# A change to a kernel

A Trainium2 kernel in raw Bass. Each change is traced through the code before it is run; then its result is given, and at the end why.

## The kernel

This version passes the check below. Parts that the changes do not touch are left out, as marked.

~~~python
from collections import namedtuple
from contextlib import ExitStack
import concourse.bass as bass
from concourse import mybir
F32 = mybir.dt.float32
F32R = mybir.dt.float32r
BF16 = mybir.dt.bfloat16
I32 = mybir.dt.int32
U32 = mybir.dt.uint32
ALU = mybir.AluOpType
ACT = mybir.ActivationFunctionType
AX = mybir.AxisListType
P = 128
HEADS = 16
EPS = 1e-5
def due(n):
    return not isinstance(n, int) or n > 0
def at(step, i, count, first=0):
    if first <= i < count:
        step(i)
def build(nc, x, ctx_in, wqT, bq, wkT, bk, wvT, bv, woT, bo, gateT, ebias, w1, w2, w3, out):
    B, S, D = x.shape
    K = ctx_in.shape[1]
    DH = D // HEADS
    E, _, HID = w1.shape
    T = B * S
    SCALE = float(DH) ** -0.5
    QUADS, PAIRS, HALVES = B // 4, B // 2, 2 * B
    HC = (HID + P - 1) // P
    CHUNK = [min(P, HID - c * P) for c in range(HC)]
    EARLY = QUADS * 3 // 4
    PART = EARLY, QUADS - EARLY
    T_OF = [4 * S * n for n in PART]
# ... lines 34 to 39 stand in the diff
    VW = 32
    B_Q = HEADS
    assert S == P and D == P and HEADS == 16 and DH == 8 and B % 4 == 0
    xs_dram = [nc.dram_tensor(f"expert_rows{i}", [E * n + SPARE, ROW], F32, kind="Internal").ap()
               for i, n in enumerate(CAP)]
    qk_dram = nc.dram_tensor("head_rows", [2, P, 4 * P + 4 * K], F32, kind="Internal").ap()
# ... lines 46 to 51 stand in the diff
        def ps(name, shape, dt=F32):
            return stack.enter_context(nc.psum_tensor(name, shape, dt))
        names = iter(range(10 ** 6))
        def sem(name):
            return stack.enter_context(nc.semaphore(name))
        wq_s, wk_s, wv_s, wo_s = (sb(n, [P, D]) for n in ("wq_s", "wk_s", "wv_s", "wo_s"))
        gate_s = sb("gate_s", [P, E])
        bq_s, bk_s, bqs_s = sb("bq_s", [P, 1]), sb("bk_s", [P, 1]), sb("bqs_s", [P, 1])
        bv_s, bo_b, bo_sum, eb_b = sb("bv_s", [P, 1]), sb("bo_b", [P, D]), sb("bo_sum", [P, D]), sb("eb_b", [P, E])
# ... lines 61 to 64 left out
        ident = sb("ident", [P, P])
        before = sb("before", [P, P], BF16)
# ... lines 67 to 81 left out
        qs, ks = sb("qs", [P, 3, 4, 2, 2, P], F32R), sb("ks", [P, 3, 4, 2 * K], F32R)
        v1 = sb("v1", [P, 8 * HEADS * VW])
# ... lines 84 to 86 left out
        rden, on, onT = sb("rden", [P, 16, 2]), sb("on", [P, 2, D]), sb("onT", [P, 2 * P])
        xn2, xn2T = sb("xn2", [P, 2, 4, D]), sb("xn2T", [P, 4 * P])
        lmax, ex, esum, rsum = sb("lmax", [P, 4]), sb("ex", [P, 4, E]), sb("esum", [P, 4]), sb("rsum", [P, 4])
        prb, biased = sb("prb", [P, 4, E]), sb("biased", [P, 4, E])
        top, topi = sb("top", [P, 4, 8]), sb("topi", [P, 4, 8], U32)
        chosen = sb("chosen", [P, 2, 5, 2, E], BF16)
        gate_w, gates = sb("gate_w", [P, 4, 2, E]), sb("gates", [P, 2, 4, 2])
        row_of = sb("row_of", [P, 2, 5, E])
# ... lines 95 to 112 stand in the diff
        free += 2 * HID
        hidT = v1[:, free:free + 2 * HC * P].rearrange("p (h c t) -> p h c t", h=2, c=HC)
# ... lines 115 to 122 stand in the diff
        hT_b, y_b = m_a, u_b
        def xT_b(t):
            return score_b[:, 1, t * P:t * P + P] if t < 2 else turned_b[:, 1, 0:P] if t == 2 else m_c[:, 0:P]
        weights, ffn_weights, consts = sem("weights"), sem("ffn_weights"), sem("consts")
        late_weights, cleared_q, cleared_v = sem("late_weights"), sem("cleared_q"), sem("cleared_v")
        ready, bo_p, bo_ready = (sem(n) for n in ("ready", "bo_p", "bo_ready"))
        spare_r, linked = sem("spare_r"), sem("linked")
        weights_h, weights_l = sem("weights_h"), sem("weights_l")
        piece_in = [sem(f"piece_in{n}") for n in range(2)]
        ATTENTION = ("stats1 var1 eps1 mean1 rstd1 shift1 xn xbo T T_e qk qh ql kh kl v v_e S max mT nm_e ST exp PV "
                     "U back rden on onT onT_e O x2 stats2 var2 eps2 mean2 rstd2 shift2 xn2 xn2T xn2T_e logits "
                     "lmax lsub ex esum rsum prb biased top topi chosen gate_w gates pos row_of place_w places "
                     "rows placed").split()
        c = namedtuple("Attention", ATTENTION)(*[sem("a_" + n) for n in ATTENTION])
        x_in, c_in = [sem(f"x_in{n}") for n in range(3)], [sem(f"c_in{n}") for n in range(3)]
        qk_out, nm_out, nm_in = sem("qk_out"), sem("nm_out"), sem("nm_in")
# ... lines 139 to 148 stand in the diff
        block = stack.enter_context(nc.Block())
        N_WEIGHTS, N_LATE, N_CONSTS, N_READY = 7, 5, 18, 3
        PIECES = 2 * E
        STACK_Q, STACK_K = 16 * 6, 16 * 3
# ... lines 153 to 156 left out
        def tile(step, t):
            if 0 <= t < NT:
                step(t, t % 4)
# ... lines 160 to 164 left out
        def settled(eng):
            eng.nop(nofuse=True)
        @block.sync
        def _(eng):
# ... lines 169 to 184 left out
            def stack_q(p):
                eng.wait_ge(qk_out, 16 * (p + 1))
                if due(4 * p - 8): eng.wait_ge(c.ST, 4 * p - 8)
# ... lines 188 to 193 left out
            def stack_k(p):
                eng.wait_ge(qk_out, 16 * (p + 1))
                eng.wait_ge(consts, N_CONSTS)
                if due(4 * p - 8): eng.wait_ge(c.ST, 4 * p - 8)
# ... lines 198 to 205 left out
            def stack_maxima(p):
                eng.wait_ge(nm_out, 16 * (p + 1))
                if due(4 * p - 8): eng.wait_ge(c.ST, 4 * p - 8)
# ... lines 209 to 216 left out
            for dst, src in ((wq_s, wqT), (wk_s, wkT), (wv_s, wvT)):
                eng.dma_start(dst[:, :], src).then_inc(weights, 16)
# ... lines 219 to 225 left out
            for dst, src in ((bo_b, bo), (eb_b, ebias)):
                n = src.shape[0]
                eng.dma_start(dst[:, :], src.rearrange("(a n) -> a n", a=1).broadcast_to((P, n))).then_inc(late_weights, 16)
            def later(n):
# ... lines 230 to 234 left out
                if 5 <= n < 5 + E - 1:
                    if n == 5:
                        eng.wait_ge(pad_rows, 2)
                    for i in range(2):
                        r = E * CAP[i] + (n - 5) * P
                        eng.dma_start(xs_dram[i][r:r + P, :], padding[:, :]).then_inc(spare_r, 16)
            for n in range(-6, QUADS + 6):
# ... lines 242 to 255 left out
                at(load_piece, n + 3, QUADS)
                later(n)
            end_rows = [eng.alloc_register(f"end_row{e}") for e in range(E)]
            def pad_ends(i):
                eng.wait_ge(ended, i + 1)
                eng.load(end_rows, ends[0:1, i, :])
# ... lines 262 to 281 stand in the diff
            def y_load(n):
                q, i = n % YB, n >= EARLY
                if n < YB: eng.wait_ge(c.ST, HALVES)
                if due(n - YB + 1): eng.wait_ge(total, n - YB + 1)
                first = (n - EARLY * i) * LG
# ... lines 287 to 303 stand in the diff
        @block.gpsimd
        def _(eng):
            made = [0]
            def const(ins):
                ins.then_inc(consts, 1)
                made[0] += 1
                eng.wait_ge(consts, made[0])
            const(eng.memset(minus_half[:, :], -0.5))
            const(eng.memset(ident[:, :], 0.0))
            const(eng.affine_select(out=ident[:, :], in_=ident[:, :], compare_op=ALU.not_equal, fill=1.0,
                                    base=0, pattern=[[-1, P]], channel_multiplier=1))
            const(eng.memset(before[:, :], 1.0))
            const(eng.affine_select(out=before[:, :], in_=before[:, :], compare_op=ALU.is_gt, fill=0.0,
                                    base=0, pattern=[[1, P]], channel_multiplier=-1))
            const(eng.memset(ones[:, :], 1.0))
            const(eng.iota(iota_e[:, :], [[1, E]], base=0, channel_multiplier=0,
                           allow_small_or_imprecise_dtypes=True))
            for i in range(2):
                const(eng.iota(region_less[:, i, :], [[CAP[i], E]], base=1 - P, channel_multiplier=0,
                               allow_small_or_imprecise_dtypes=True))
            const(eng.memset(upto_e[:, :, :], 1.0))
            const(eng.affine_select(out=upto_e[:, :, :], in_=upto_e[:, :, :], compare_op=ALU.is_ge, fill=0.0,
                                    base=0, pattern=[[1, E], [-1, E]], channel_multiplier=0))
            for i, dst in enumerate((row_of[:, 1, 4, :], second_row[:, :])):
# ... lines 328 to 334 stand in the diff
            assert made[0] == N_CONSTS
            eng.memset(padding[:, 0:D], 0.0).then_inc(pad_rows, 1)
            eng.memset(padding[:, D:ROW].bitcast(I32), NOWHERE).then_inc(pad_rows, 1)
            def clear_values(p):
                part = v1[:, p * 2 * HEADS * VW:(p + 1) * 2 * HEADS * VW]
                eng.memset(part, 0.0).then_inc(cleared_v, 1)
                eng.wait_ge(cleared_v, 2 * p + 1)
                settled(eng)
                eng.memset(part.rearrange("p (n w) -> p n w", w=VW)[:, :, DH:DH + 1], 1.0).then_inc(cleared_v, 1)
            def rstd(m, var, used, eps, mean, rstd_, shift, mv, ve, mn, rs, sh):
                def run(n):
# ... lines 346 to 349 left out
                    eng.tensor_scalar(ve[:, h, :], mv[:, h, :, 1], EPS, None, ALU.add).then_inc(eps, 1)
                    eng.tensor_scalar(mn[:, h, :], mv[:, h, :, 0], -1.0, None, ALU.mult).then_inc(mean, 1)
# ... lines 352 to 357 left out
                    eng.tensor_tensor(sh[:, h, :], mn[:, h, :], rs[:, h, :], ALU.mult).then_inc(shift, 1)
                return run
            def keep_input(p):
# ... lines 361 to 364 left out
                eng.tensor_tensor(x2[:, 2 * p:2 * p + 2, :], x_s[:, p % 3, :].rearrange("p (b d) -> p b d", b=2),
                                  bo_sum[:, :].unsqueeze(1).broadcast_to((P, 2, D)), ALU.add).then_inc(c.xbo, 1)
            def gated_rows(b):
# ... lines 368 to 372 left out
                eng.tensor_tensor(rows[:, h, :, 0:D], xn2[:, n % 2, u:u + 1, :].broadcast_to((P, 2, D)),
                                  gates[:, n % 2, u, :].unsqueeze(2).broadcast_to((P, 2, D)), ALU.mult).then_inc(c.rows, 1)
# ... lines 375 to 391 left out
            rstd2 = rstd(4, c.var2, c.xn2, c.eps2, c.mean2, c.rstd2, c.shift2, mv2, ve2, mn2, rs2, sh2)
            for n in range(-6, QUADS - 2):
# ... lines 394 to 397 left out
                at(scatter, 4 * n - 4, B)
                at(scatter, 4 * n - 3, B)
                at(scatter, 4 * n - 2, B)
                at(scatter, 4 * n - 1, B)
# ... lines 402 to 419 stand in the diff
                if part == 0:
                    gated_rows(b)
                else:
# ... lines 423 to 434 stand in the diff
                eng.memset(qs[:, p, :, :, :, :].bitcast(F32), 0.0).then_inc(cleared_q, 1)
            clear_queries(0)
            eng.wait_ge(weights, 16 * N_WEIGHTS)
            for dst, src in ((wq_p, wq_s), (wk_p, wk_s)):
                eng.tensor_scalar(dst[:, :].rearrange("p (h d e) -> p h e d", e=2, d=DH),
                                  src[:, :].rearrange("p (h e d) -> p h e d", e=2, d=DH),
                                  SCALE if src is wq_s else 1.0, None, ALU.mult).then_inc(ready, 1)
            eng.tensor_scalar(bqs_s[:, :], bq_s[:, :], SCALE, None, ALU.mult).then_inc(ready, 1)
            eng.wait_ge(bo_p, 1)
            eng.tensor_tensor(bo_sum[:, :], bo_b[:, :], m_c[:, 0:D], ALU.add).then_inc(bo_ready, 1)
            def stats1(b):
# ... lines 446 to 449 left out
                eng.bn_stats(st1[:, b % 4, :], x_s[:, p % 3, u * D:u * D + D]).then_inc(c.stats1, 1)
# ... lines 451 to 456 left out
            def low_q(p):
# ... lines 458 to 460 left out
                eng.scalar_tensor_tensor(out=qk[:, p % 2, QL], in0=m_a[:, 0:2 * P], scalar=bqs_s[:, 0:1],
                                         in1=qk[:, p % 2, QH], op0=ALU.add, op1=ALU.subtract).then_inc(c.ql, 1)
            def low_k(p):
# ... lines 464 to 466 left out
                eng.scalar_tensor_tensor(out=qk[:, p % 2, KL], in0=m_a[:, 2 * P:2 * P + 2 * K], scalar=bk_s[:, 0:1],
                                         in1=qk[:, p % 2, KH], op0=ALU.add, op1=ALU.subtract).then_inc(c.kl, 1)
# ... lines 469 to 480 left out
            def divide(m):
                eng.wait_ge(c.rden, m + 1)
                if due(m): eng.wait_ge(c.onT, m)
                eng.tensor_tensor(on[:, :, :].rearrange("p b (t j d) -> p (b t) j d", j=2, d=DH),
                                  o_all[:, :, 0:2 * DH + 2].rearrange("p t (j e) -> p t j e", j=2)[:, :, :, 0:DH],
                                  rden[:, :, :].unsqueeze(3).broadcast_to((P, 16, 2, DH)), ALU.mult).then_inc(c.on, 1)
            def residual(m):
                eng.wait_ge(c.O, m + 1)
                eng.wait_ge(c.xbo, m + 1)
                two = x2[:, 2 * m:2 * m + 2, :].rearrange("p b d -> p (b d)")
                eng.tensor_tensor(two, m_c[:, 0:2 * D], two, ALU.add).then_inc(c.x2, 1)
            def stats2(b):
                eng.wait_ge(c.x2, b // 2 + 1)
                if due(b - 3): eng.wait_ge(c.var2, b - 3)
                settled(eng)
                eng.bn_stats(st2[:, b % 4, :], x2[:, b, :]).then_inc(c.stats2, 1)
            def var2(b):
                n, u = b // 4, b % 4
                eng.wait_ge(c.stats2, b + 1)
                if due(n - 1): eng.wait_ge(c.shift2, n - 1)
                settled(eng)
                eng.bn_aggr(mv2[:, n % 2, u, :], st2[:, u, :]).then_inc(c.var2, 1)
# ... lines 503 to 505 left out
            def logit_max(n):
                eng.wait_ge(c.logits, n + 1)
                if due(n): eng.wait_ge(c.lsub, n)
                eng.tensor_reduce(lmax[:, :], logit, AX.X, ALU.max).then_inc(c.lmax, 1)
            def logit_shift(n):
                eng.wait_ge(c.lmax, n + 1)
                if due(n): eng.wait_ge(c.prb, n)
                eng.tensor_tensor(ex[:, :, :], logit, over_e(lmax[:, :]), ALU.subtract).then_inc(c.lsub, 1)
            def ex_sum(n):
                eng.wait_ge(c.ex, n + 1)
                if due(n): eng.wait_ge(c.rsum, n)
                eng.tensor_reduce(esum[:, :], ex[:, :, :], AX.X, ALU.add).then_inc(c.esum, 1)
            def share(n):
                eng.wait_ge(c.esum, n + 1)
                if due(n): eng.wait_ge(c.prb, n)
                eng.reciprocal(rsum[:, :], esum[:, :]).then_inc(c.rsum, 1)
            def probabilities(n):
                eng.wait_ge(c.rsum, n + 1)
                if due(n): eng.wait_ge(c.gate_w, n)
                eng.tensor_tensor(prb[:, :, :], ex[:, :, :], over_e(rsum[:, :]), ALU.mult).then_inc(c.prb, 1)
            def bias(n):
                eng.wait_ge(c.prb, n + 1)
                if due(n): eng.wait_ge(c.topi, 4 * n)
                eng.tensor_tensor(biased[:, :, :], prb[:, :, :], eb_b[:, :].unsqueeze(1).broadcast_to((P, 4, E)),
                                  ALU.add).then_inc(c.biased, 1)
            def best(b):
                eng.wait_ge(c.biased, b // 4 + 1)
                if due(b - 3): eng.wait_ge(c.topi, b - 3)
                settled(eng)
                eng.max(top[:, b % 4, :], biased[:, b % 4, :]).then_inc(c.top, 1)
            def best_index(b):
                eng.wait_ge(c.top, b + 1)
                if due(b // 4): eng.wait_ge(c.chosen, b // 4)
                settled(eng)
                eng.max_index(topi[:, b % 4, :], top[:, b % 4, :], biased[:, b % 4, :]).then_inc(c.topi, 1)
            def one_hot(n):
                eng.wait_ge(c.topi, 4 * n + 4)
                if due(n - 1): eng.wait_ge(c.pos, n - 1)
                if due(n - 1): eng.wait_ge(c.place_w, n - 1)
                eng.tensor_tensor(
                    chosen[:, n % 2, 0:4, :, :],
                    iota_e[:, :].unsqueeze(1).unsqueeze(1).broadcast_to((P, 4, 2, E)),
                    topi[:, :, 0:2].unsqueeze(3).broadcast_to((P, 4, 2, E)), ALU.is_equal).then_inc(c.chosen, 1)
            def gate_parts(n):
                eng.wait_ge(c.chosen, n + 1)
                if due(n): eng.wait_ge(c.gates, n)
                eng.tensor_tensor(gate_w[:, :, :, :], chosen[:, n % 2, 0:4, :, :],
                                  prb[:, :, :].unsqueeze(2).broadcast_to((P, 4, 2, E)), ALU.mult).then_inc(c.gate_w, 1)
            def gate_sums(n):
                eng.wait_ge(c.gate_w, n + 1)
                if due(4 * n - 4): eng.wait_ge(c.rows, 4 * n - 4)
                eng.tensor_reduce(gates[:, n % 2, :, :], gate_w[:, :, :, :], AX.X, ALU.add).then_inc(c.gates, 1)
            def rank(n):
                h = n % 2
                eng.wait_ge(c.pos, n + 1)
                if due(n): eng.wait_ge(c.row_of, n)
                if due(n - 1): eng.wait_ge(c.place_w, n - 1)
                eng.tensor_tensor(
                    row_of[:, h, :, :], m_b[:, 4 * E:9 * E].rearrange("p (b e) -> p b e", e=E),
                    (second_row[:, :] if n == EARLY else row_of[:, 1 - h, 4, :]).unsqueeze(1).broadcast_to((P, 5, E)),
                    ALU.add).then_inc(c.row_of, 1)
            def place_parts(n):
                h = n % 2
                eng.wait_ge(c.row_of, n + 1)
                if due(n): eng.wait_ge(c.places, n)
                eng.tensor_tensor(place_w[:, :, :, :], chosen[:, h, 0:4, :, :],
                                  row_of[:, h, 0:4, :].unsqueeze(2).broadcast_to((P, 4, 2, E)),
                                  ALU.mult).then_inc(c.place_w, 1)
            def place_sums(n):
                eng.wait_ge(c.place_w, n + 1)
                for h in range(2):
                    if due(n - 1): eng.wait_ge(scat[h], 64 * (n - 1))
                with nc.allow_low_precision(reason="row numbers are whole and below 2**24"):
                    eng.tensor_reduce(places[:, n % 2, :, :], place_w[:, :, :, :], AX.X, ALU.add).then_inc(c.places, 1)
# ... lines 580 to 584 left out
            def link(ins):
                ins.then_inc(linked, 1)
                made[0] += 1
                eng.wait_ge(linked, made[0])
            def sums(out, parts):
                link(eng.tensor_reduce(out, parts, AX.X, ALU.add))
# ... lines 591 to 618 stand in the diff
                at(logit_max, n - 2, QUADS)
                at(var2, 4 * n - 3, B)
                at(logit_shift, n - 2, QUADS)
                at(low_q, 2 * n + 4, PAIRS)
                at(maxima, 8 * n + 10, HALVES)
                at(ex_sum, n - 2, QUADS)
                at(low_k, 2 * n + 4, PAIRS)
                at(clear_queries, 2 * n + 5, 3)
                at(share, n - 2, QUADS)
                at(residual, 2 * n - 1, PAIRS)
# ... lines 629 to 663 left out
                at(place_sums, n - 2, QUADS)
# ... lines 665 to 669 left out
                at(residual, 2 * n, PAIRS)
                at(low_part, n + 1, QUADS)
                at(stats2, 4 * n, B)
                at(stats2, 4 * n + 1, B)
                at(maxima, 8 * n + 17, HALVES)
# ... lines 675 to 681 stand in the diff
                if due(t - 1): eng.wait_ge(f.hT, t - 1)
                eng.tensor_tensor(hid[:, h, :], h3_b[h][:, 0:HID], act[:, h, :], ALU.mult).then_inc(f.hid, 1)
            def hidden(t, q):
                h = q % 2
                eng.wait_ge(f.hT, t + 1)
                if due(t - 1): eng.wait_ge(f.y, t - 1)
                eng.tensor_copy(hidT[:, h, :, :],
                                hT_b[:, 0:HC * P].rearrange("p (c t) -> p c t", c=HC)).then_inc(f.hT_e, 1)
            def tokens_low(t, q):
                eng.wait_ge(f.xT_h, max(t + 1, 2))
                if t == 0: eng.wait_ge(qk_out, 16 * PAIRS)
                if due(t - 3): eng.wait_ge(f.h, t - 3)
                eng.tensor_tensor(xsT_l[:, q, :], xT_b(t), xsT_h[:, q, :], ALU.subtract).then_inc(f.xT_l, 1)
            def add_up(n):
                q, whole = n % YB, x2[:, n * LG:n * LG + LG, :]
                eng.wait_ge(y_in[q], (n - q) * 4 + 16)
# ... lines 698 to 742 stand in the diff
            var2(4 * n - 3)
            logit_shift(k)
            ex_sum(k)
            share(k)
            residual(2 * n - 1)
            probabilities(k)
            stats2(4 * n - 2)
            bias(k)
            denominators(2 * n)
            best(4 * k)
            stats2(4 * n - 1)
# ... lines 754 to 758 left out
            var2(4 * n - 1)
            best(4 * k + 3)
            best_index(4 * k + 1)
            best_index(4 * k + 2)
            best_index(4 * k + 3)
            one_hot(k)
            gate_parts(k)
            tile(tokens_low, 0)
            tile(tokens_low, 1)
            place(k)
            denominators(2 * n + 1)
# ... lines 770 to 785 stand in the diff
        def _(eng):
            eng.wait_ge(ready, N_READY)
            def normalise1(b):
# ... lines 789 to 791 left out
                eng.activation(xn[:, b % 4, :], x_s[:, p % 3, u * D:u * D + D], ACT.Identity,
                               bias=sh1[:, p % 2, u:u + 1], scale=rs1[:, p % 2, u:u + 1]).then_inc(c.xn, 1)
# ... lines 794 to 797 left out
            def high_q(p):
                eng.wait_ge(c.qk, p + 1)
                if due(p - 1): eng.wait_ge(qk_out, 16 * (p - 1))
                eng.activation(qk[:, p % 2, QH], m_a[:, 0:2 * P], ACT.Identity, bias=bqs_s[:, 0:1]).then_inc(c.qh, 1)
            def high_k(p):
                eng.wait_ge(c.qk, p + 1)
                if due(p - 1): eng.wait_ge(qk_out, 16 * (p - 1))
                eng.activation(qk[:, p % 2, KH], m_a[:, 2 * P:2 * P + 2 * K], ACT.Identity,
                               bias=bk_s[:, 0:1]).then_inc(c.kh, 1)
            def values(p):
                part = 2 * HEADS * VW
                eng.wait_ge(c.v, p + 1)
                eng.wait_ge(cleared_v, min(2 * p + 2, 8))
                if due(4 * p - 12): eng.wait_ge(c.PV, 4 * p - 12)
                eng.activation(
                    v1[0:K, p % 4 * part:p % 4 * part + part].rearrange("k (n w) -> k n w", w=VW)[:, :, 0:DH],
                    m_a[0:K, 0:2 * D].rearrange("k (n d) -> k n d", d=DH), ACT.Copy).then_inc(c.v_e, 1)
# ... lines 815 to 818 left out
            def exps(g):
                eng.wait_ge(c.ST, g + 1)
                if due(g - 1): eng.wait_ge(c.PV, g - 1)
                eng.activation(pT[0:K, g % 2 * 1024:g % 2 * 1024 + 1024].rearrange("k (a t) -> k a t", a=2),
                               turned_b[0:K, :, :], ACT.Exp).then_inc(c.exp, 1)
            def context(m):
                eng.wait_ge(c.PV, 4 * m + 4)
# ... lines 826 to 838 left out
            def normed(n):
                eng.wait_ge(c.xn2T, n + 1)
                if due(n): eng.wait_ge(c.logits, n)
                eng.activation(xn2T[:, :], m_b[:, :], ACT.Copy).then_inc(c.xn2T_e, 1)
            def router(n):
                eng.wait_ge(c.lsub, n + 1)
                eng.activation(ex[:, :, :], ex[:, :, :], ACT.Exp).then_inc(c.ex, 1)
# ... lines 846 to 883 left out
            def tokens_high(t, q):
                eng.wait_ge(f.xT, max(t + 1, 2))
                if t == 0: eng.wait_ge(qk_out, 16 * PAIRS)
                if due(t - 3): eng.wait_ge(f.h, t - 3)
                eng.activation(xsT_h[:, q, :], xT_b(t), ACT.Copy).then_inc(f.xT_h, 1)
            def silu(t, q):
                h = q % 2
                eng.wait_ge(f.h, t + 1)
                if due(t - 1): eng.wait_ge(f.hid, t - 1)
                eng.activation(act[:, h, :], h1_b[h][:, 0:HID], ACT.Silu).then_inc(f.act, 1)
            def result(t, q):
                eng.wait_ge(f.y, t + 1)
                if due(t - q): eng.wait_ge(tile_out[q], (t - q) * 4)
                eng.activation(y_s[:, q, :], y_b[:, 0:D], ACT.Copy).then_inc(f.y_e, 1)
            def store(n):
                eng.wait_ge(total, n + 1)
                dst = out.rearrange("b s d -> s b d")[:, n * LG:n * LG + LG, :]
                eng.dma_start(dst, x2[:, n * LG:n * LG + LG, :]).then_inc(stored[n % YB], 16)
# ... lines 902 to 908 left out
            for r in range(NT + 2):
# ... lines 910 to 915 left out
                    normalise2(4 * n + 1)
                if r == 2:
                    normalise2(4 * n + 2)
# ... lines 919 to 934 stand in the diff
                eng.wait_ge(stored[q], 16 * (QUADS // YB))
        @block.tensor
        def _(eng):
            eng.wait_ge(consts, N_CONSTS)
            eng.wait_ge(late_weights, 16 * N_LATE)
            eng.matmul(m_c[:, 0:D], bv_s[:, 0:1].broadcast_to((P, P)), wo_s[:, :],
                       start=True, stop=True).then_inc(bo_p, 1)
            eng.wait_ge(bo_ready, 1)
            def keep_clock_up(n, into=m_c):
                for _ in range(n):
                    eng.matmul(into[:, :], ones[:, :], ones[:, 0:1].broadcast_to((P, 512)), start=True, stop=True)
# ... lines 946 to 984 left out
            def turn_maxima(p):
# ... lines 986 to 989 left out
                eng.transpose(m_c[0:2 * HEADS, 0:P], nm[:, p % 2, :], ident[:, :]).then_inc(c.mT, 1)
            def turned_scores(g):
# ... lines 992 to 1002 left out
                ins.then_inc(c.ST, 1)
            def mix(g):
# ... lines 1005 to 1017 left out
                ins.then_inc(c.PV, 1)
            def turn_back(m):
# ... lines 1020 to 1023 left out
                else:
                    if due((m - 3) // 2): eng.wait_ge(c.row_of, (m - 3) // 2)
# ... lines 1026 to 1028 left out
            def turn_normed(n):
                eng.wait_ge(c.xn2, 4 * n + 4)
                eng.wait_ge(c.on, min(2 * n + 4, PAIRS))
                if due(n): eng.wait_ge(c.row_of, n)
# ... lines 1033 to 1041 left out
            def ranks(n):
                eng.wait_ge(c.chosen, n + 1)
                eng.wait_ge(c.on, min(2 * n + 5, PAIRS))
                picked = chosen[:, n % 2, :, :, :]
                for k in range(2):
                    eng.matmul(m_b[:, 4 * E:9 * E], before[:, :], picked[:, :, k, :], start=(k == 0), stop=False)
                for b in range(4):
                    for k in range(2):
                        ins = eng.matmul(m_b[:, (5 + b) * E:9 * E], ones[:, :],
                                         picked[:, b:b + 1, k, :].broadcast_to((P, 4 - b, E)),
                                         start=False, stop=(b == 3 and k == 1))
                ins.then_inc(c.pos, 1)
# ... lines 1054 to 1067 left out
            for n in range(-6, QUADS):
# ... lines 1069 to 1102 left out
                at(turned_scores, 8 * n + 7, HALVES)
                at(turn_inputs, 2 * n + 5, PAIRS)
                at(mix, 8 * n + 6, HALVES)
                at(scores, 8 * n + 13, HALVES)
# ... lines 1107 to 1113 stand in the diff
            def expert(t, group):
# ... lines 1115 to 1124 stand in the diff
                if t >= 4: eng.wait_ge(f.xT_l, t)
                eng.transpose(xT_b(t), xs[:, q, 0:D], ident[:, :]).then_inc(f.xT, 1)
            def up(t, q):
                h = q % 2
                eng.wait_ge(f.xT_l, 3 if t == 1 else t + 1)
                if due(t - 1): eng.wait_ge(f.hid, t - 1)
                e = expert(t, t - q)
                tok = xsT_h[:, q, :], xsT_l[:, q, :]
                cols = bass.ds(e * HID, HID)
                three_passes(eng, h1_b[h][:, 0:HID], tok, (w1_h[:, cols], w1_l[:, cols]))
                three_passes(eng, h3_b[h][:, 0:HID], tok, (w3_h[:, cols], w3_l[:, cols])).then_inc(f.h, 1)
            def turn_hidden(t, q):
                h = q % 2
                eng.wait_ge(f.hid, t + 1)
                if due(t): eng.wait_ge(f.hT_e, t)
                for k in range(HC):
                    ins = eng.transpose(hT_b[0:CHUNK[k], k * P:k * P + P],
                                        hid[:, h, k * P:k * P + CHUNK[k]], ident[:, :])
                ins.then_inc(f.hT, 1)
            def down(t, q):
                h = q % 2
                eng.wait_ge(f.hT_e, t + 1)
                if due(t): eng.wait_ge(f.y_e, t)
                e = expert(t, t - t % 4 if q == 0 else t - t % 4 + 4)
                for k in range(HC):
                    ins = eng.matmul(y_b[:, 0:D], hidT[0:CHUNK[k], h, k, :],
                                     w2_s[0:CHUNK[k], k, bass.ds(e * D, D)],
# ... lines 1152 to 1161 stand in the diff
            turn_back(PAIRS - 1)
            out_proj(PAIRS - 2)
            experts(0)
            for r in range(NT + 2):
# ... lines 1166 to 1176 stand in the diff
    import concourse.bacc as bacc
    from concourse.bass_utils import run_bass_kernel_spmd
    p = "L0_xattn_"
    laid = {
# ... lines 1181 to 1196 left out
~~~

## The check

Each version is built for the chip and then run in the instruction-level simulator with its race detector on. The run must end, and the outputs must be finite and agree with the reference within bounds. A version can fail by a data race, a semaphore race, a deadlock, NaN or inf, wrong values, a read of memory that it has not written, or a refusal by the build. The simulator fills memory that was never written with NaN and refuses most reads of bytes that still belong to an earlier tile.

## Change 1, to the kernel above

~~~diff
--- before.py
+++ after.py
@@ -34,6 +34,7 @@
     CAP = [n + P for n in T_OF]
     NT_OF = [2 * n // P + E - 1 for n in T_OF]
     NT, NT0 = sum(NT_OF), NT_OF[0]
+    assert NT0 <= P
     SPARE = (E - 1) * P
     ROW = D + 1
     NOWHERE = 4 * T
@@ -46,6 +47,7 @@
     nm_dram = nc.dram_tensor("maxima", [2, 2 * B_Q * P], F32, kind="Internal").ap()
     y_dram = [nc.dram_tensor(f"expert_results{i}", [2 * n, D], F32, kind="Internal").ap()
               for i, n in enumerate(T_OF)]
+    table_dram = nc.dram_tensor("tile_table", [2, 2, P], I32, kind="Internal").ap()
     with ExitStack() as stack:
         def sb(name, shape, dt=F32):
             return stack.enter_context(nc.sbuf_tensor(name, shape, dt))
@@ -95,18 +97,20 @@
         place_w, places = sb("place_w", [P, 4, 2, E]), sb("places", [P, 2, 4, 2], I32)
         rows = sb("rows", [P, 2, 2, ROW])
         second_row = sb("second_row", [P, E])
-        region_less = sb("region_less", [1, 2, E])
-        upto_e = sb("upto_e", [1, E, E])
-        cnt, ntile, jump = sb("cnt", [1, E], I32), sb("ntile", [1, E], I32), sb("jump", [1, E])
-        part, upto = sb("part", [1, E, E]), sb("upto", [1, E])
-        tvec, passed, skip = sb("tvec", [1, NT0]), sb("passed", [1, NT0]), sb("skip", [1, NT0])
-        passes, skips = sb("passes", [1, NT0, E]), sb("skips", [1, NT0, E])
+        region_less = sb("region_less", [P, 2, E])
+        upto_e = sb("upto_e", [P, E, E])
+        cnt, ntile, jump = sb("cnt", [P, E], I32), sb("ntile", [P, E], I32), sb("jump", [P, E])
+        part, upto = sb("part", [P, E, E]), sb("upto", [P, E])
+        tvec, passed, skip = sb("tvec", [P, 1]), sb("passed", [P, 1]), sb("skip", [P, 1])
+        passes, skips = sb("passes", [P, E]), sb("skips", [P, E])
+        tile_col = sb("tile_col", [P, 2, 2], I32)
         ends = sb("ends", [1, 2, E], I32)
         t_exp, t_row = sb("t_exp", [1, 8 + (NT + 3) // 4 * 4], I32), sb("t_row", [1, NT], I32)
-        where = sb("where", [P, 4], I32)
-        xs = v1[:, 0:4 * ROW].rearrange("p (q r) -> p q r", q=4)
+        NX = 12
+        old_q = qs[:, :, :, :, :, :].rearrange("p r s e b q -> p r (s e b q)").bitcast(F32)
+        xs = old_q[:, 2, 0:NX * ROW].rearrange("p (q r) -> p q r", q=NX)
         xsT_h, xsT_l = (qk[:, n, 0:4 * P].rearrange("p (q t) -> p q t", q=4) for n in range(2))
-        free = 4 * ROW
+        free = 0
         act = v1[:, free:free + 2 * HID].rearrange("p (h n) -> p h n", h=2)
         free += 2 * HID
         hid = v1[:, free:free + 2 * HID].rearrange("p (h n) -> p h n", h=2)
@@ -115,8 +119,7 @@
         free += 2 * HC * P
         y_s = v1[:, free:free + 4 * D].rearrange("p (q d) -> p q d", q=4)
         LG, YB = 4, 4
-        old_q = qs[:, :, :, :, :, :].rearrange("p r s e b q -> p (r s e b q)").bitcast(F32)
-        both = old_q[:, 0:YB * LG * 2 * D].rearrange("p (y g k d) -> p y g k d", y=YB, g=LG, k=2)
+        both = old_q[:, 0:2, :].rearrange("p r n -> p (r n)").rearrange("p (y g k d) -> p y g k d", y=YB, g=LG, k=2)
         score_b, turned_b = ps("score_b", [P, 2, 512]), ps("turned_b", [P, 2, 512])
         u_b, m_a, m_b, m_c = (ps(n, [P, 512]) for n in ("u_b", "m_a", "m_b", "m_c"))
         h1_b, h3_b = (score_b[:, 0, :], score_b[:, 1, :]), (turned_b[:, 0, :], turned_b[:, 1, :])
@@ -139,10 +142,10 @@
         stacked_q, stacked_k = sem("stacked_q"), sem("stacked_k")
         scat = [sem(f"scat{n}") for n in range(2)]
         table, ended, padded, pad_rows = sem("table"), sem("ended"), sem("padded"), sem("pad_rows")
-        blank = sem("blank")
-        EXPERTS = "xT xT_h xT_l where h act hid hT hT_e y y_e".split()
+        counted, table_out = sem("counted"), sem("table_out")
+        EXPERTS = "xT xT_h xT_l h act hid hT hT_e y y_e".split()
         f = namedtuple("Experts", EXPERTS)(*[sem("f_" + n) for n in EXPERTS])
-        tile_in = [sem(f"tile_in{n}") for n in range(4)]
+        tile_in = [sem(f"tile_in{n}") for n in range(NX)]
         tile_out = [sem(f"tile_out{n}") for n in range(4)]
         y_in = [sem(f"y_in{n}") for n in range(YB)]
         added, total, stored = sem("added"), sem("total"), [sem(f"stored{n}") for n in range(YB)]
@@ -262,20 +265,30 @@
                 for reg in end_rows:
                     row = bass.RuntimeValue.of_register_unchecked(reg).with_bounds(min_val=0, max_val=E * CAP[i] - P)
                     eng.dma_start(xs_dram[i][bass.ds(row, P), :], padding[:, :]).then_inc(padded, 16)
+            def write_table(i):
+                n, first = NT_OF[i], NT0 * i
+                eng.wait_ge(counted, 2 * (i + 1))
+                eng.wait_ge(linked, 1)
+                for k in range(2):
+                    eng.dma_start(table_dram[i, k].rearrange("(p a) -> p a", a=1), tile_col[:, i, k:k + 1]
+                                  ).then_inc(table_out, 16)
+                eng.wait_ge(table_out, 32 * (i + 1))
+                for k, dst in enumerate((t_row[0:1, first:first + n], t_exp[0:1, 4 + first:4 + first + n])):
+                    eng.dma_start(dst, table_dram[i, k:k + 1, 0:n]).then_inc(table, 16)
             def tiles_ready(i):
                 for h in range(2):
                     eng.wait_ge(scat[h], 16 * 4 * sum(PART[:i + 1]))
                 eng.wait_ge(padded, 16 * E * (i + 1))
                 eng.wait_ge(spare_r, 16 * 2 * (E - 1))
-                eng.wait_ge(table, 2 * (i + 1))
+                eng.wait_ge(table, 32 * (i + 1))
             def tile_load(t, q):
                 i = t >= NT0
-                if t == 0:
-                    eng.wait_ge(c.PV, HALVES - 12)
-                if due(t - 3): eng.wait_ge(f.xT, t - 3)
-                if due(t - 3): eng.wait_ge(f.where, t - 3)
+                if t == 0: eng.wait_ge(c.ST, HALVES - 8)
+                if due(t - NX + 1):
+                    eng.wait_ge(f.xT, t - NX + 1)
+                    eng.wait_ge(tile_out[q], ((t - NX) // 4 + 1) * 16)
                 row = eng.value_load(t_row[0:1, t:t + 1], min_val=0, max_val=E * CAP[i] + SPARE - P)
-                eng.dma_start(xs[:, q, :], xs_dram[i][bass.ds(row, P), :]).then_inc(tile_in[q], 16)
+                eng.dma_start(xs[:, t % NX, :], xs_dram[i][bass.ds(row, P), :]).then_inc(tile_in[t % NX], 16)
             def results_there(i):
                 for q in range(4):
                     eng.wait_ge(tile_out[q], 16 * ((sum(NT_OF[:i + 1]) - q + 3) // 4))
@@ -287,17 +300,21 @@
                 src = y_dram[i].rearrange("(p b k) d -> p b k d", p=P, k=2)[:, first:first + LG, :, :]
                 eng.dma_start(both[:, q, :, :, :], src).then_inc(y_in[q], 16)
             pad_ends(0)
+            write_table(0)
             tiles_ready(0)
             for t in range(NT):
-                if t == NT0 - 12:
+                if t == NT0 - 30:
+                    write_table(1)
+                if t == NT0 - 20:
                     pad_ends(1)
                 if t == NT0:
                     tiles_ready(1)
                 tile(tile_load, t)
-                if t == NT0 + 5:
+                n = t - NT0 - 10
+                if n == 0:
                     results_there(0)
-                if t >= NT0 + 5 and (t - NT0 - 5) % 2 == 0:
-                    at(y_load, (t - NT0 - 5) // 2, EARLY)
+                if n >= 0 and n % 2 == 0:
+                    at(y_load, n // 2, EARLY)
             results_there(1)
             for n in range(EARLY, QUADS):
                 y_load(n)
@@ -328,7 +345,7 @@
                 const(eng.iota(dst, [[CAP[i], E]], base=0, channel_multiplier=0, allow_small_or_imprecise_dtypes=True))
             for i, dst in enumerate((place_of[:, 0:4 * EARLY, :], place_of[:, 4 * EARLY:B, :])):
                 const(eng.iota(dst, [[2, 4 * PART[i]], [1, 2]], base=0, channel_multiplier=2 * 4 * PART[i]))
-            const(eng.iota(tvec[:, :], [[1, NT0]], base=0, channel_multiplier=0,
+            const(eng.iota(tvec[:, :], [[1, 1]], base=0, channel_multiplier=1,
                            allow_small_or_imprecise_dtypes=True))
             const(eng.memset(chosen[:, :, :, :, :], 0.0))
             const(eng.memset(ks[:, :, :, :].bitcast(F32), 1.0))
@@ -402,18 +419,14 @@
                 at(rstd2, n + 1, QUADS)
                 at(rstd1, 2 * n + 11, PAIRS)
                 at(clear_values, 2 * n + 11, 4)
-            def keep_places(t, q):
-                eng.wait_ge(tile_in[q], (t - q) * 4 + 16)
-                if due(t - q): eng.wait_ge(tile_out[q], (t - q) * 4)
-                settled(eng)
-                eng.tensor_copy(where[:, q:q + 1], xs[:, q, D:ROW].bitcast(I32)).then_inc(f.where, 1)
             def results(t, q):
                 i = t >= NT0
                 eng.wait_ge(f.y_e, t + 1)
-                eng.wait_ge(f.where, t + 1)
+                if t < NX: eng.wait_ge(tile_in[t], 16)
                 settled(eng)
+                where = xs[:, t % NX, D:ROW].bitcast(I32)
                 eng.indirect_dma_start(
-                    y_dram[i], bass.IndirectOffsetOnAxis(ap=where[:, q:q + 1], axis=0), y_s[:, q, :], None,
+                    y_dram[i], bass.IndirectOffsetOnAxis(ap=where, axis=0), y_s[:, q, :], None,
                     bounds_check=2 * T_OF[i] - 1, oob_is_err=False).then_inc(tile_out[q], 16)
             def part_of_sending(n):
                 b, part = divmod(n, 3)
@@ -423,12 +436,11 @@
                     send(b, part - 1)
             for r in range(-2, NT + 2):
                 tile(results, r - 2)
-                if r == 3:
+                if r == 5:
                     rstd2(QUADS - 1)
-                for n, first in ((QUADS - 3, -2), (QUADS - 2, 14), (QUADS - 1, 27)):
-                    if first <= r < first + 12:
-                        part_of_sending(12 * n + r - first)
-                tile(keep_places, r + 1)
+                for n, first in ((QUADS - 3, -2), (QUADS - 2, 22), (QUADS - 1, 46)):
+                    if r in range(first, first + 24, 2):
+                        part_of_sending(12 * n + (r - first) // 2)
         @block.vector
         def _(eng):
             def clear_queries(p):
@@ -591,28 +603,22 @@
             def tile_counts(i):
                 last = sum(PART[:i + 1])
                 eng.wait_ge(c.row_of, last)
-                final = row_of[0:1, (last - 1) % 2, 4, :]
-                eng.tensor_copy(ends[:, i, :], final).then_inc(ended, 1)
+                final = row_of[:, (last - 1) % 2, 4, :]
+                eng.tensor_copy(ends[:, i, :], final[0:1, :]).then_inc(ended, 1)
                 link(eng.tensor_tensor(cnt[:, :], final, region_less[:, i, :], ALU.subtract))
                 link(eng.tensor_scalar(ntile[:, :], cnt[:, :], P.bit_length() - 1, None, ALU.logical_shift_right))
                 link(eng.tensor_scalar(jump[:, :], ntile[:, :], -float(P), float(CAP[i]), ALU.mult, ALU.add))
                 link(eng.tensor_tensor(part[:, :, :], upto_e[:, :, :],
-                                       ntile[:, :].unsqueeze(1).broadcast_to((1, E, E)), ALU.mult))
+                                       ntile[:, :].unsqueeze(1).broadcast_to((P, E, E)), ALU.mult))
                 sums(upto[:, :], part[:, :, :])
             def tile_rows(i):
-                n, first = NT_OF[i], NT0 * i
-                link(eng.tensor_tensor(passes[:, 0:n, :], tvec[:, 0:n].unsqueeze(2).broadcast_to((1, n, E)),
-                                       upto[:, :].unsqueeze(1).broadcast_to((1, n, E)), ALU.is_ge))
-                link(eng.tensor_tensor(skips[:, 0:n, :], passes[:, 0:n, :],
-                                       jump[:, :].unsqueeze(1).broadcast_to((1, n, E)), ALU.mult))
-                sums(skip[:, 0:n], skips[:, 0:n, :])
-                eng.scalar_tensor_tensor(out=t_row[:, first:first + n], in0=tvec[:, 0:n], scalar=float(P),
-                                         in1=skip[:, 0:n], op0=ALU.mult, op1=ALU.add).then_inc(table, 1)
-            def tile_experts(i):
-                n, first = NT_OF[i], 4 + NT0 * i
-                sums(passed[:, 0:n], passes[:, 0:n, :])
-                eng.tensor_scalar(t_exp[:, first:first + n], passed[:, 0:n], float(E - 1), None, ALU.min
-                                  ).then_inc(table, 1)
+                link(eng.tensor_tensor(passes[:, :], tvec[:, :].broadcast_to((P, E)), upto[:, :], ALU.is_ge))
+                link(eng.tensor_tensor(skips[:, :], passes[:, :], jump[:, :], ALU.mult))
+                sums(skip[:, :], skips[:, :])
+                sums(passed[:, :], passes[:, :])
+                eng.scalar_tensor_tensor(out=tile_col[:, i, 0:1], in0=tvec[:, :], scalar=float(P),
+                                         in1=skip[:, :], op0=ALU.mult, op1=ALU.add).then_inc(counted, 1)
+                eng.tensor_scalar(tile_col[:, i, 1:2], passed[:, :], float(E - 1), None, ALU.min).then_inc(counted, 1)
             link(eng.memset(t_exp[:, :], 0))
             for n in range(-6, QUADS - 1):
                 at(var2, 4 * n - 4, B)
@@ -675,7 +681,6 @@
                 if n == EARLY + 1:
                     tile_counts(0)
             tile_rows(0)
-            tile_experts(0)
             def gated(t, q):
                 h = q % 2
                 eng.wait_ge(f.act, t + 1)
@@ -698,45 +703,50 @@
                 eng.tensor_tensor(whole, whole, both[:, q, :, 0, :], ALU.add).then_inc(added, 1)
                 eng.wait_ge(added, n + 1)
                 eng.tensor_tensor(whole, whole, both[:, q, :, 1, :], ALU.add).then_inc(total, 1)
-            def pick(n):
-                for u in range(4):
-                    best(4 * n + u)
-            def index(n):
-                for u in range(4):
-                    best_index(4 * n + u)
-                one_hot(n)
-                gate_parts(n)
-            def gate(n):
-                ex_sum(n)
-                share(n)
-                probabilities(n)
-                bias(n)
             def place(n):
                 rank(n)
                 place_parts(n)
                 gate_sums(n)
                 place_sums(n)
             def last_quads(r):
-                n, m = QUADS - 2, QUADS - 1
                 if r == 2:
+                    stats2(B - 4)
+                    stats2(B - 3)
+                if r == 3:
                     stats2(B - 2)
                     stats2(B - 1)
-                    var2(B - 4)
-                    var2(B - 3)
-                if r == 3:
-                    var2(B - 2)
-                    var2(B - 1)
-                for k, first in ((n, 6), (m, 18)):
+                if r == 4:
+                    for b in range(B - 4, B):
+                        var2(b)
+                for n, first in ((QUADS - 2, 6), (QUADS - 1, 26)):
                     if r == first:
-                        logit_max(k)
-                        logit_shift(k)
-                    if r == first + 2: gate(k)
-                    if r == first + 3: pick(k)
-                    if r == first + 4: index(k)
-                    if r == first + 6: place(k)
-                if r == 30: tile_counts(1)
-                if r == 31: tile_rows(1)
-                if r == 32: tile_experts(1)
+                        logit_max(n)
+                        logit_shift(n)
+                    if r == first + 2:
+                        ex_sum(n)
+                        share(n)
+                    if r == first + 3:
+                        probabilities(n)
+                        bias(n)
+                    if r in (first + 4, first + 5):
+                        b = 4 * n + 2 * (r - first - 4)
+                        best(b)
+                        best(b + 1)
+                    if r in (first + 6, first + 7):
+                        b = 4 * n + 2 * (r - first - 6)
+                        best_index(b)
+                        best_index(b + 1)
+                    if r == first + 8:
+                        one_hot(n)
+                        gate_parts(n)
+                    if r == first + 10:
+                        rank(n)
+                        place_parts(n)
+                    if r == first + 11:
+                        gate_sums(n)
+                        place_sums(n)
+                if r == 39: tile_counts(1)
+                if r == 41: tile_rows(1)
             n, k = QUADS - 1, QUADS - 3
             var2(4 * n - 4)
             logit_max(k)
@@ -770,16 +780,13 @@
             divide(2 * n + 1)
             residual(2 * n)
             for r in range(NT + 2):
+                if r == 1: residual(PAIRS - 1)
+                tile(gated, r)
+                tile(tokens_low, r + 2)
                 tile(hidden, r - 1)
-                if r == 1:
-                    residual(PAIRS - 1)
-                    stats2(B - 4)
-                    stats2(B - 3)
-                tile(tokens_low, r + 2)
-                tile(gated, r)
                 last_quads(r)
-                if r >= NT0 + 7 and (r - NT0 - 7) % 2 == 0:
-                    at(add_up, (r - NT0 - 7) // 2, EARLY)
+                if r >= NT0 + 9 and (r - NT0 - 9) % 2 == 0:
+                    at(add_up, (r - NT0 - 9) // 2, EARLY)
             for n in range(EARLY, QUADS):
                 add_up(n)
         @block.scalar
@@ -919,16 +926,16 @@
                     normalise2(4 * n + 3)
                 if r == 4: normed(n)
                 if r == 7: router(n)
-                if r == 9:
+                if r == 20:
                     normalise2(4 * m)
                     normalise2(4 * m + 1)
-                if r == 10:
+                if r == 21:
                     normalise2(4 * m + 2)
                     normalise2(4 * m + 3)
-                if r == 16: normed(m)
-                if r == 19: router(m)
-                if r >= NT0 + 8 and (r - NT0 - 8) % 2 == 0:
-                    at(store, (r - NT0 - 8) // 2, EARLY)
+                if r == 24: normed(m)
+                if r == 27: router(m)
+                if r >= NT0 + 10 and (r - NT0 - 10) % 2 == 0:
+                    at(store, (r - NT0 - 10) // 2, EARLY)
             for n in range(EARLY, QUADS):
                 store(n)
             for q in range(YB):
@@ -1107,7 +1114,7 @@
                 at(turn_heads, 2 * n, PAIRS)
                 at(mix, 8 * n + 7, HALVES)
                 at(project, 2 * n + 5, PAIRS)
-            eng.wait_ge(table, 2)
+            eng.wait_ge(table, 32)
             eng.wait_ge(ffn_weights, 16 * HC)
             eng.wait_ge(weights_l, PIECES)
             near = [eng.alloc_register(f"expert{n}") for n in range(8)]
@@ -1115,10 +1122,10 @@
                 return eng.snap(near[t - group + 4], min_val=0, max_val=E - 1)
             def experts(group):
                 if group < NT0 <= group + 4:
-                    eng.wait_ge(table, 4)
+                    eng.wait_ge(table, 64)
                 eng.load(near, t_exp[0:1, group:group + 8])
             def tokens(t, q):
-                eng.wait_ge(tile_in[q], (t - q) * 4 + 16)
+                eng.wait_ge(tile_in[t % NX], 16 * (t // NX + 1))
                 if t == 0: eng.wait_ge(c.max, HALVES)
                 if t == 2: eng.wait_ge(c.exp, HALVES)
                 if t == 3: eng.wait_ge(c.x2, PAIRS)
@@ -1152,10 +1159,10 @@
                                      start=(k == 0), stop=(k == HC - 1))
                 ins.then_inc(f.y, 1)
             def last_quads(r):
-                for n, first in ((QUADS - 2, 3), (QUADS - 1, 15)):
+                for n, first in ((QUADS - 2, 3), (QUADS - 1, 23)):
                     if r == first: turn_normed(n)
                     if r == first + 2: logits(n)
-                    if r == first + 8: ranks(n)
+                    if r == first + 12: ranks(n)
             tile(tokens, 0)
             tile(tokens, 1)
             ranks(QUADS - 3)
@@ -1166,11 +1173,11 @@
                 tile(up, r)
                 if r % 4 == 3 and r + 1 < NT + 2:
                     experts(r + 1)
-                tile(turn_hidden, r - 1)
                 if r == 0: turn_heads(PAIRS - 1)
                 if r == 1: out_proj(PAIRS - 1)
                 tile(tokens, r + 2)
                 tile(down, r - 2)
+                tile(turn_hidden, r - 1)
                 last_quads(r)
 def kernel(**inputs):
     import numpy as np
~~~

### Trace

1. The hunks in order.
 - Constants: adds `assert NT0 <= P`.
 - DRAM: adds `table_dram [2,2,P]`.
 - SBUF: table scratch grows from 1 to P partitions. `tile_col` is new and `where` is gone. `xs` moves from `v1` (4 slots) to row 2 of `old_q` with `NX = 12` slots. `free` starts at 0. `both` becomes rows 0 and 1.
 - Semaphores: `blank` and `f.where` go; `counted` and `table_out` come; `tile_in` has 12.
 - Sync: `write_table`; `table` counts by 16; `tile_load` has new waits and slot `t % NX`; the y schedule moves.
 - GpSimd: `tvec` iota; `keep_places` removed; `results` reads the indices in `xs`; sends are spaced by two.
 - Vector: tables run per partition, `last_quads` is spread, and the loop order changes.
 - Scalar: later rounds.
 - TensorE: `table` waits 32/64, `tile_in[t % NX]`, `turn_hidden` last, later rounds.

2. Sizes of the moved views. One row of `qs` is 4*2*2*128 = 2048 fp32. `xs` needs 12*129 = 1548, which fits. `both` needs 4*4*2*128 = 4096, exactly two rows. The two do not overlap. `v1` loses 516 columns of use, so its users only move down.

3. Does `xs` overwrite queries still in use? `if t == 0: eng.wait_ge(c.ST, HALVES - 8)` covers pairs up to PAIRS-3. Row 2 holds pairs with p % 3 == 2. B is not printed. With B = 64, PAIRS = 32, the last such pair is 29 and it ends at ST = 120 = HALVES-8, which holds. With B = 32, pair 14 would need 60 against a wait of 56. The rounds speak for 64: sends reach r = 68, before tile NT0, so NT0 must be large (8*12+E-1, which is 103 for E = 8). This place is clean for B = 64 only.

4. Does `act` at `v1[:, 0:...]` meet live values? `silu(0)` waits `f.h` at 1. `up(0)` follows every `mix` in TensorE's order, and matmuls complete in program order, so all reads of `v1` precede it.

5. Table arithmetic. `final = row_of[:, ..., 4, :]` must be equal on all partitions. Block 4 of `chosen` is zero by the memset, so the `before` matmul adds nothing there and the `ones` matmuls give column totals. The starting row has `channel_multiplier=0`. It is uniform. `tvec` is now the partition number, so partition t of `tile_col` holds tile t, and NT0 = 103 fits in 128. One const replaces one const, so 18 stands.

6. Table transport. Two ops give `counted` 2(i+1). Two DMAs give `table_out` 32(i+1), waited in full before the read back. Two more give `table` 32, then 64. `linked >= 1` is the memset of `t_exp`, the first link. At group 100, `100 < 103 <= 104` waits 64. `write_table(1)` sits at t = 73 and needs vector round 41, which needs tiles only up to 43. There is no cycle here.

7. Late rounds. `logits(14)` is at r = 5 and `logit_max` at 6; router at 7 and `ex_sum` at 8; `one_hot` at 14, `ranks` at 15, `rank` at 16, `place_sums` at 17, then sends from 22. For quad 15: normalise at 20/21, turn at 23, logits at 25, max at 26, one-hot at 34, ranks at 35, rank at 36, counts at 39, sends from 46. `normalise2(60)` to `normalise2(63)` need the gated rows of quad 13, which gpsimd finishes at r = 16. Each producer comes earlier than its consumer.

8. Reordered TensorE loop. `down(r-2)` needs `hidden(r-2)` from vector round r-1. `turn_hidden(r-1)` needs `gated(r-1)`, also from round r-1. `hidden(r-1)` comes last in vector's round. At r = 1, `residual(PAIRS-1)` precedes `gated(1)`, and `tokens(3)` waits `c.x2`. Part of the scalar loop is left out; the printed lines show no cycle.

9. The xs ring, writer side. `eng.dma_start(xs[:, t % NX, :], ...).then_inc(tile_in[t % NX], 16)`. Tile 0 goes to slot 0, tile 4 to slot 4, tile 8 to slot 8, tile 12 to slot 0. Load 12 waits `f.xT` at 1 and `tile_out[0]` at ((0)//4+1)*16 = 16, the scatter of tile 0. `results` takes its indices from `xs[:, t % NX, D:ROW]`, matching the writer.

10. The xs ring, TensorE reader. Does it use the same slot? In `tokens` the hunk changes only the wait: `eng.wait_ge(tile_in[t % NX], 16 * (t // NX + 1))`. That hunk covers ten old lines, 1115 to 1124, ending at `if t == 3:`. The following printed lines are untouched: `eng.transpose(xT_b(t), xs[:, q, 0:D], ident[:, :])`. `tile` calls `step(t, t % 4)`, so q = t % 4. Tile 4 waits for slot 4 and reads slot 0, which holds tile 0. Tile 8 reads slot 0 too. Slots 4 to 11 are never read by the transpose.

11. What follows from that in time? `tokens(8)` runs at TensorE round 6 and reads slot 0, columns 0 to 127. Load 12 writes slot 0 after `f.xT >= 1` and `tile_out[0] >= 16`. The latter follows `result(0)` and `down(0)`, TensorE round 2. `tokens(4)` precedes `down(0)` in round 2, so that read is ordered. `tokens(8)` is four rounds later, and nothing load 12 waits on includes it. In the other direction, `tokens(8)` waits only `tile_in[8] >= 16` and `f.xT_l >= 8`, which say nothing of load 12; the Trainium skill's DMA page states that nothing orders DMAs across engines except completion semaphores. So a DMA write and a TensorE read of the same bytes are unordered. Load 13 against `tokens(9)` on slot 1 repeats it.

12. The values are also wrong: tile 4 multiplies the rows of tile 0, perhaps with another expert's weights, and scatters them to tile 4's places. The numbers stay finite, so the fault would show at the final comparison.

13. Remaining place: y loads. Sync does `results_there(0)` at t = 113, needing tile 102 scattered, which takes loads only up to about 106. `add_up(k)` at round 112+2k follows `y_load(k)` at t = 113+2k. This closes.

14. Weighing. The stale index `q` in the transpose gives both an unordered pair, load 12 against `tokens(8)`, and wrong finite results. The race lies in the semaphore graph whatever the timing and is met during the run, before outputs are compared. The forecast is a data race on slot 0 of `xs`, with wrong values behind it.

Verdict before the run: it fails with a data race (chance of passing: 3 in 100).

### Result

The version failed with a data race.

~~~text
RaceCondition: Single-core race (core 0)
READ(qs) without proper synchronization with prior op WRITE(qs) that updates tile_in0 to 32, but this READ only waited on tile_in0 >= 16. The prior op is SDMA packets on HWDGE queue of SP (qSPDynamicHW) engines 0,1,2,3,4,5,6,7,8,9,10,11,12,13,14,15 (#517 on engine 0).
Prior Instruction I-1318 :  SP DMACopy out=[dt.float32@qs_set+4096:[[6144, 128], [1, 129]], R64[SP_bcreg0_lo:SP_bcreg0_hi]] in=[dt.float32@expert_rows0_set:R[SP_tmp_1316][[129, 128], [1, 129]], R64[SP_bcreg0_lo:SP_bcreg0_hi]] queue=qSPDynamicHW mode=Copy oob_is_err=True cce_op=AluOpType.bypass single_packet=False ant_dge_precooked=True  update:S[tile_in0]+=16
Current Instruction I-18233 :  PE Matmult wait:S[f_xT_l]>=8 out=[dt.float32@m_c_set:[[512, 128], [1, 128]]] in=[dt.float32@ident_set:[[128, 128], [1, 128]], dt.float32@qs_set+4096:[[6144, 128], [1, 128]]] start_tensor_calc=True stop_tensor_calc=True is_transpose=True tile_size=(128, 128) tile_position=(0, 0)  update:S[f_xT]++1
~~~

## Trying a fix

Step 10 already found this: the transpose still reads `xs[:, q, 0:D]`. The message's write, which brings `tile_in0` to 32, is load 12 into slot 0; its read, waiting `f_xT_l` for 8, is `tokens(8)`. The transpose must read slot `t % NX`, as the load, its wait and `results` do.

~~~diff
--- before.py
+++ after.py
@@ -1131,5 +1131,5 @@
                 if t == 3: eng.wait_ge(c.x2, PAIRS)
                 if t >= 4: eng.wait_ge(f.xT_l, t)
-                eng.transpose(xT_b(t), xs[:, q, 0:D], ident[:, :]).then_inc(f.xT, 1)
+                eng.transpose(xT_b(t), xs[:, t % NX, 0:D], ident[:, :]).then_inc(f.xT, 1)
             def up(t, q):
                 h = q % 2
~~~

Each transpose now reads the slot whose `tile_in` it waits for, and load t + 12 waits for both that transpose and the scatter that reads the indices. No count or space changes. The spaced tail rounds and the `table` waits close on recount. The remaining risk is a second fault behind the first, in left-out lines of the scalar loop or in the reach of the queries in row 2, which rests on B = 64. Chance of passing: 82 in 100.

The patched version passed the check.

The run confirms that, with the read at `t % NX`, slot, wait and reuse guard agree and the check passes; the patched version was not run on a chip. The patch cures the fault and gives up nothing: all 12 slots stay. No other place to mend shows. One remark in the forecast is false: the row 2 reach "rests on B = 64". Any B with PAIRS % 3 == 2 is clean there, B = 40 for one.

## Why change 1 failed

The deciding rule comes from the code and the message: a wait for one slot's load does not by itself order a read of another slot against a later load into that other slot. Before the change, load, wait and transpose all used `q` over four slots, and load t waited `f.xT` >= t - 3, which covers the transpose of tile t - 4, the slot's last.

A chip would be harmed too: even with lucky timing, tile 4 takes the rows of tile 0. The wrong values themselves were not run.

The trace in hindsight. The forecast was right, by the real cause. Step 10 decided it by finding the unchanged `q`, and step 11 named the very pair in the message. Two side remarks are false, and neither touches the verdict. Step 3 calls its place clean for B = 64 only, but any B with PAIRS % 3 == 2 is clean, B = 40 for one: its last row 2 pair is then PAIRS-3, which ends at HALVES-8. Step 8 says `hidden(r-1)` comes last in the vector round, but `last_quads(r)` and `add_up` follow it; it is only the last of the three `tile` calls. Step 1's "`turn_hidden` last" is loose in the same way: `last_quads(r)` follows it in the TensorE round, and it is the last of the `tile` calls there. Steps 3, 5, 6, 7 and 13 take their numbers from B = 64 and, for NT0 = 103, also from E = 8, neither printed. Step 8 leaves part of the scalar loop unseen. The patched version settles those doubts for the check, as it keeps those lines. The second fault, wrong values in step 12, was not run to a comparison; the patched version does not have it.

To carry over. When a ring gets a new slot count, list every writer, reader, wait and reuse guard of the buffer, including unchanged lines near the hunk, and check that every access uses the same slot index and that the guards cover the slot's last uses. Here the wait moved to `t % NX` while the read beside it stayed at `t % 4`.
